# A change to a kernel

A Trainium2 kernel in Tile. Each change is traced through the code before it is run; then its result is given, and at the end why.

## The inputs

From the reference program:

~~~python
kernel_name = 'mk_prb_d1_jaxref_r2_013e1a'
_drawn_inputs = setup_inputs
def setup_inputs(seed: int=0):
    np.random.seed(seed)
    _w = jnp.asarray
    def _L0_attn_setup():
        import jax, jax.numpy as jnp
        import numpy as np
        H = 2048
        D = H // 4
        key = jax.random.key(seed)
        k1, k2, k3, k4, k5 = jax.random.split(key, 5)
        x = jax.random.normal(k1, (4, 2048, H), dtype=jnp.float32)
        s_in = 1.0 / np.sqrt(H)
        Wqkv = jax.random.normal(k2, (H, 3 * D), dtype=jnp.float32) * s_in
        bqkv = jax.random.normal(k3, (3 * D,), dtype=jnp.float32) * 0.01
        Wo = jax.random.normal(k4, (D, H), dtype=jnp.float32) * (1.0 / np.sqrt(D))
        bo = jax.random.normal(k5, (H,), dtype=jnp.float32) * 0.01
        return {'x': x, 'Wqkv': Wqkv, 'bqkv': bqkv, 'Wo': Wo, 'bo': bo}
    _L0_attn_in = _L0_attn_setup()
    def _L0_ffn_setup():
        import jax, jax.numpy as jnp
        import numpy as np
        IN_F = 2048
        OUT_F = 2048
        RANK = 8
        NUM_EXPERTS = 64
        TOP_K = 16
        ROUTER_DIM = 16
        ALPHA = 32
        SCALING = ALPHA / TOP_K
        BOTTLENECK = NUM_EXPERTS * RANK
        key = jax.random.key(seed)
        ks = jax.random.split(key, 5)
        x = jax.random.normal(ks[0], (4, 2048, IN_F), dtype=jnp.float32)
        bound_a = float(np.sqrt(6.0 / IN_F))
        A_w = jax.random.uniform(ks[1], (BOTTLENECK, IN_F), jnp.float32, -bound_a, bound_a)
        B_w = jax.random.normal(ks[2], (OUT_F, BOTTLENECK), dtype=jnp.float32) * 0.02
        Wq_w = jax.random.normal(ks[3], (ROUTER_DIM, IN_F), dtype=jnp.float32) * 0.02
        keys = jax.random.normal(ks[4], (NUM_EXPERTS, ROUTER_DIM), dtype=jnp.float32) * 0.01
        return {'x': x, 'A_w': A_w, 'B_w': B_w, 'Wq_w': Wq_w, 'keys': keys}
    _L0_ffn_in = _L0_ffn_setup()
    _d = {'L0_attn_x': _L0_attn_in['x'], 'L0_attn_Wqkv': _L0_attn_in['Wqkv'], 'L0_attn_bqkv': _L0_attn_in['bqkv'], 'L0_attn_Wo': _L0_attn_in['Wo'], 'L0_attn_bo': _L0_attn_in['bo'], 'L0_ffn_A_w': _L0_ffn_in['A_w'], 'L0_ffn_B_w': _L0_ffn_in['B_w'], 'L0_ffn_Wq_w': _L0_ffn_in['Wq_w'], 'L0_ffn_keys': _L0_ffn_in['keys']}
    _x0 = _d['L0_attn_x']
    _d['L0_attn_x'] = jax.random.normal(jax.random.fold_in(jax.random.key(seed), 1), (2, 2048, 2048), dtype=_x0.dtype)
    del _x0
    return _d
def setup_inputs(seed=0):
    import zlib
    import numpy as np
    out = dict(_drawn_inputs(seed))
    spreads = {}
    factors = {'L0_attn_bqkv': 5.802, 'L0_attn_bo': 5.737}
    for name, (base, spread) in spreads.items():
        noise = np.random.default_rng([zlib.crc32(name.encode()), seed]).standard_normal(out[name].shape)
        drawn = base * np.exp(spread * noise) if base else spread * noise
        out[name] = jnp.asarray(drawn.astype(out[name].dtype))
    for name, factor in factors.items():
        out[name] = (out[name] * factor).astype(out[name].dtype)
    return out
~~~

## The kernel

This version passes the check below. Parts that the changes do not touch are left out, as marked.

~~~python
from contextlib import ExitStack
import concourse.bass as bass
import concourse.tile as tile
from concourse import mybir
from concourse.masks import make_identity
from concourse._compat import with_exitstack
F32 = mybir.dt.float32
FR = mybir.dt.float32r
AF = mybir.ActivationFunctionType
ALU = mybir.AluOpType
AX = mybir.AxisListType
PSUM = bass.MemoryType.PSUM
# ... lines 13 to 16 left out
D = 512
ND = D // P
# ... lines 19 to 30 left out
class Ring:
    def __init__(self, pool, *tags):
        self.pool, self.tags, self.n = pool, tags, 0
    def __call__(self, shape, dtype, name):
        t = self.tags[self.n % len(self.tags)]
        self.n += 1
        n = 1
        for k in shape[1:]:
            n *= k
        whole = self.pool.tile([shape[0], n], dtype, name=name, tag=t, bufs=1)
        flat = whole[:, :n]
        if len(shape) == 2:
            return flat
        axes = [f"a{j}" for j in range(len(shape) - 1)]
        sizes = dict(zip(axes[1:], shape[2:]))
        return flat.rearrange(f"p ({' '.join(axes)}) -> p {' '.join(axes)}", **sizes)
PASSES = ((1, 0), (0, 1), (0, 0))
@with_exitstack
def attn_ffn_kernel(ctx: ExitStack, tc, x, xT, wq, wv, wob, bqk, bv, bo, keysT, out):
# ... lines 50 to 53 left out
    BPB = SEQ // T
# ... lines 55 to 58 left out
    const = ctx.enter_context(tc.tile_pool(name="const", bufs=1))
    sb = ctx.enter_context(tc.tile_pool(name="sb", bufs=1))
    psum = ctx.enter_context(tc.tile_pool(name="psum", bufs=1, space=PSUM))
    def big(*js):
        return Ring(sb, *(f"B{j}" for j in js))
    def wide(*js):
        return Ring(sb, *(f"G{j}" for j in js))
    def half(*js):
        return Ring(sb, *(f"H{j}" for j in js))
    def mid(*js):
        return Ring(sb, *(f"h{j}" for j in js))
    order = [(f"B{j}", 1024) for j in range(37)] + [(f"G{j}", 17 * 64) for j in range(10)]
    order += [(f"h{j}", 9 * 64) for j in range(4)] + [(f"H{j}", 512) for j in range(9)]
    for tag, words in order:
        sb.tile([P, words], F32, name=f"slot{tag}", tag=tag, bufs=1)
# ... lines 74 to 82 left out
    def behind(*keys):
        ctx_ = ExitStack()
        for k in keys:
            ctx_.enter_context(tc.issue_after(last[k].ins))
        return ctx_
# ... lines 88 to 91 left out
    def product(ps, st, mv, first, end):
        for n, (a_, b_) in enumerate(PASSES):
            last["pe"] = nc.tensor.matmul(
                ps, st(a_), mv(b_), start=first and n == 0, stop=end and n == 2
# ... lines 96 to 100 left out
    kp_d = [
        [dram.tile([P, 2, 2, 2, P], F32, name=f"kp_d{kb}_{n}") for n in range(7)] for kb in range(NB)
    ]
    v_d = [scratch(f"v_d{i}_", NT) for i in range(NB)]
    oz_d = [dram.tile([2, ND, P, T], F32, name=f"oz_d{i}") for i in range(NB)]
    sq_d = [[dram.tile([P, HC * P], F32, name=f"sq_d{k}_{fp}") for fp in range(NFP)] for k in range(4)]
    sv_d = [[dram.tile([P, HC // 2, VH], F32, name=f"sv_d{k}_{g}") for g in range(2)] for k in range(4)]
    tw_d = [[dram.tile([P, 2, 2, T], F32, name=f"tw_d{p}_{kk}") for kk in range(ND)] for p in range(2)]
# ... lines 109 to 117 left out
    r_xh = big(*range(22))
    r_xs = big(22, 23, 24)
    r_mb = big(25, 26)
    r_ev = big(27, 28, 29)
    r_xc = Ring(sb, "H7", "H8", "B30", "B31")
    r_wu = Ring(sb, "B34", "B35", "G8", "G9", "B36", "B32", "B33")
    r_wh = wide(0, 1, 2, 3, 4, 5, 6, 7)
    r_ws = mid(0, 1, 2, 3)
# ... lines 126 to 130 left out
    bv_sb = const.tile([P, ND], F32, name="bv_sb")
    kblk = const.tile([P, NT, NE], F32, name="kblk")
    bqk_sb = const.tile([P, 2 * ND], F32, name="bqk_sb")
# ... lines 134 to 143 left out
    def row_stats(mv, xs, parts, st):
        for xt in xs:
            for h in range(xt.shape[1] // 512):
                nc.vector.bn_stats(st[:, parts, :], xt[:, h * 512 : (h + 1) * 512])
                parts += 1
        if parts == 4:
            nc.vector.bn_aggr(mv, st)
        return parts
    def stats_steps(i, r, cols, out):
        v, tiles = {}, {}
        per = C // cols
        def load(k):
            if k < NT * per:
# ... lines 157 to 159 left out
                with behind("hi"):
                    nc.scalar.dma_start(tiles[k], x[r0 : r0 + P, c * cols : (c + 1) * cols])
        def rows(k):
            t, c = divmod(k, per)
            if k == 0:
                v["mv"] = const.tile([P, NT, 2], F32, name="mv", bufs=2)
                for n in range(len(r.tags) - 2):
                    load(n)
            if c == 0:
                v["st"] = const.tile([P, 4, 6], F32, name="st6", bufs=2)
                v["parts"] = 0
            load(k + len(r.tags) - 2)
            v["parts"] = row_stats(v["mv"][:, t, :], [tiles[k]], v["parts"], v["st"])
# ... lines 173 to 203 left out
    def weights(src, shape, eng=None, queue=None):
        ws = r_ws([P, *shape], F32, "ws")
        issued = (queue or nc.sync).dma_start(ws, src)
        if queue is None:
            last["sp"] = issued
# ... lines 209 to 214 left out
        at = 0 if h == 0 else VH - RD
# ... lines 216 to 233 left out
    def values(i, xn, steps):
        qr = router_in()
        for h in range(2):
            ps = [acc() for t in range(NT)]
            for c2 in range(NCH // 2):
                with behind(*(["ev"] if h == 1 and c2 else [])):
# ... lines 240 to 248 left out
                if h == 1:
                    with behind("sp", "pe", "dve"):
                        steps[c2]()
            flush()
            for t in range(NT):
                values_out(i, t, h, r_ev, qr, ps[t])
        return qr
    def first_block():
        xs0 = [r_xs, r_xs, r_xs] + [big(j) for j in range(16, 21)]
# ... lines 258 to 261 left out
        def load(t, cols):
# ... lines 263 to 270 left out
        def normal(t):
            st = const.tile([P, 4, 6], F32, name="st6", bufs=2)
            row_stats(mv[:, t, :], rows[t], 0, st)
# ... lines 274 to 286 left out
        def turn(t, g0=0, g1=NCH // 4):
            sl = slice(t * P, (t + 1) * P)
            for g in range(g0, g1):
# ... lines 290 to 294 left out
                for part in range(2):
                    for j in range(4):
                        hi, lo = (xn[4 * g + j][:, a, sl] for a in range(2))
                        pj = pt[:, j * P : (j + 1) * P]
                        if part == 0:
# ... lines 300 to 318 left out
        load(0, 512)
# ... lines 320 to 322 left out
        def pieces(n):
            with behind("row", "nm", "mul"):
# ... lines 325 to 330 left out
        load(1, 1024)
        ps = [acc() for t in range(NT)]
        for t in range(NT):
            if t + 1 < NT:
                with behind("row"):
                    normal(t + 1)
            if t == 0:
                pieces(6)
                load(2, 1024)
            for c2 in range(N2):
                if t + 1 < NT and c2 == 2:
                    scale(t + 1)
                if t == 0 and c2 == 4:
                    pieces(N2)
                    load(3, 1024)
                    constants()
                if t + 1 < NT and c2 == 6:
                    with behind("pe"):
# ... lines 349 to 351 left out
        for t in range(NT):
            values_out(0, t, 0, r_ev, qr, ps[t])
# ... lines 354 to 359 left out
        for t in range(NT):
            values_out(0, t, 1, r_ev, qr, ps[t])
# ... lines 362 to 415 left out
    def feature_out(i, f, ps, gx, u=None):
        kind, n = divmod(f, ND)
        if kind < 2:
            ev = r_ev([P, T], F32, "ev")
# ... lines 420 to 425 left out
        else:
            zt = r_ev([P, T], F32, "zt")
# ... lines 428 to 433 left out
    def ftile(i, f, xn, gx, then=None):
        ps = acc()
        kind, dc = divmod(f, ND)
        fh, n = divmod(dc, 2)
        whole = []
        for ch in range(2):
            w = r_wu([P, HC, P], F32, "wu")
            last["sp"] = nc.sync.dma_start(w.rearrange("p k f -> p (k f)"), wq[fh, ch, 2 * kind + n])
# ... lines 442 to 456 left out
    def four_sums(w00, w01, w10, w11, dst):
# ... lines 458 to 462 left out
        with behind("store"):
            for k, w in enumerate((w11, w00, w10, w01)):
# ... lines 465 to 477 left out
    PHASES = ("P1", "P2", "P6", "P5", "P3", "P7", "P4")
    WHERE = {"P1": (0, 0), "P2": (0, 1), "P4": (1, 1), "P5": 0, "P6": 1, "P7": 2, "P3": 3}
    GROUPS = ((10, 11, 12, 13), (16, 17, 18, 19), (20, 21, 0, 1), (2, 3, 4, 5))
    T_SLOTS = (14, 15, 30, 31, 22, 23, 24, 36, 34, 35, 32, 33)
    PAIRS = range(1, NB // 2)
    NCP = HC // 2
    xg, tsp, gfs, stat_steps = {}, {}, {}, {}
    ITEMS = {
        ph: ["V", *range(NFP)] if ph in ("P2", "P3") else [*range(NFP), "V"] for ph in PHASES
# ... lines 487 to 492 left out
    def fetch(n):
# ... lines 494 to 504 left out
        last["sp"] = nc.sync.dma_start(ws, src)
# ... lines 506 to 509 left out
    def x_steps(j, ch, a):
        n = 2 * ch + a
        at = {0: 0, 2: 1, 1: 2, 3: 3}[n]
        group = GROUPS[at if j % 2 else 3 - at]
        def load(cp):
            t = big(group[cp])([P, 2, T], F32, "xq")
# ... lines 516 to 519 left out
            )
            xg[j, ch, a, cp] = t
        def norm(cp):
            t, mb = xg[j, ch, a, cp], mbs[2 * j + a]
            nc.vector.tensor_tensor(t, t, mb[:, 0:1, :].to_broadcast([P, 2, T]), ALU.subtract)
            nc.vector.tensor_tensor(t, t, mb[:, 1:2, :].to_broadcast([P, 2, T]), ALU.mult)
        return (
            [lambda cp=cp: load(cp) for cp in range(NCP)],
            [lambda cp=cp: norm(cp) for cp in range(NCP)],
        )
    def split_steps(j, ph, ch, a):
        def one(cp):
            t = xg[j, ch, a, cp]
            hi, lo = (r_t([P, 2, T], FR, "t") for k in range(2))
            split_hi(hi, t)
            split_lo(lo, t, hi)
            tsp[j, ph, cp] = hi, lo
        return [lambda cp=cp: one(cp) for cp in range(NCP)]
    def sum_steps(j, eng, to, x0, x1, op):
        def one(cp):
            eng.tensor_tensor(xg[(j, *to, cp)], xg[(j, *x0, cp)], xg[(j, *x1, cp)], op)
        return [lambda cp=cp: one(cp) for cp in range(NCP)]
    def mixed(*lists):
        n = max(map(len, lists))
        return [
            st for k in range(n) for ls in lists
            for st in ls[k * len(ls) // n : (k + 1) * len(ls) // n]
        ]
    def beside(j, ph):
        b00, b01, b10, b11 = (0, 0), (0, 1), (1, 0), (1, 1)
        more = j + 1 in PAIRS
        s0, s1 = stat_steps.get(2 * j + 2), stat_steps.get(2 * j + 3)
        if ph == "P1":
            t3 = sum_steps(j, nc.vector, b01, b11, b01, ALU.subtract)
            n10, n01, n11 = x_steps(j, *b10), x_steps(j, *b01), x_steps(j, *b11)
            if j > PAIRS[0]:
                return [], mixed(split_steps(j, "P2", *b10), n01[1], n11[1], t3)
            return (
                [n10[0], n01[0], n11[0]],
                mixed(n10[1], split_steps(j, "P2", *b10)) + mixed(n01[1], n11[1]),
            )
        if ph == "P2":
            t3 = sum_steps(j, nc.vector, b01, b11, b01, ALU.subtract) if j == PAIRS[0] else []
            return [], mixed(
                t3, sum_steps(j, nc.vector, b00, b01, b00, ALU.add), split_steps(j, "P6", *b00)
            )
        if ph == "P6":
# ... lines 567 to 600 stand in the diff
        i0, i1 = 2 * j, 2 * j + 1
        if it == "V":
            t_of = [(t, p[:, :VH]) for t, p in enumerate(ps)]
            X_, Y_ = XV, YV
            if ph == "P1":
                X_[j] = r_xv([P, NT, VH], F32, "xv")
            if ph == "P5":
                Y_[j] = [r_yv([P, 2, VH], F32, "yv") for k in range(2)]
            x_at = lambda t: X_[j][:, t, :]
            y_at = lambda t: Y_[j][t // 2][:, t % 2, :]
        else:
            t_of = [(it, ps)]
            if ph == "P1" and it % 2 == 0:
                XU[j, it // 2] = r_xu([P, 2, T], F32, "xu")
            if ph == "P5" and it % 2 == 0:
                g = GROUPS[0 if j % 2 else 3]
                YU[j, it // 2] = big(g[it // 2])([P, 2, T], F32, "yu")
            x_at = lambda f: XU[j, f // 2][:, f % 2, :]
            y_at = lambda f: YU[j, f // 2][:, f % 2, :]
        def result(i, h, n, p, u):
            if it == "V":
                values_out(i, n, h, r_vs, qr, p, u)
            else:
                feature_out(i, ND * (n // 2) + 2 * h + n % 2, p, gx, u)
        if it == "V" and ph in ("P2", "P3"):
            for n, p in t_of:
                u = x_at(n) if ph == "P2" else y_at(n)
                nc.vector.tensor_tensor(qr[:, n, :RD], p[:, :RD], u[:, :RD], ALU.add)
        for n, p in t_of:
            if ph == "P1":
                nc.scalar.copy(x_at(n), p)
            elif ph == "P2":
                result(i0, 0, n, p, x_at(n))
            elif ph == "P6":
                nc.vector.tensor_tensor(x_at(n), x_at(n), p, ALU.add)
            elif ph == "P5":
                nc.vector.tensor_tensor(y_at(n), x_at(n), p, ALU.add)
            elif ph == "P3":
                result(i1, 0, n, p, y_at(n))
            elif ph == "P7":
                result(i1, 1, n, p, y_at(n))
                nc.vector.tensor_tensor(x_at(n), x_at(n), p, ALU.add)
            else:
                result(i0, 1, n, p, x_at(n))
    def phase(j, ph, n):
        loads, steps = beside(j, ph)
        if not loads or callable(loads[0]):
            loads = [loads]
        ops = [tsp[j, ph, cp] for cp in range(NCP)]
        qr, gx = None, {}
        i = 2 * j + (ph in ("P3", "P7"))
        for m, it in enumerate(ITEMS[ph]):
            with behind("sp"):
                for st in loads.pop(0) if loads else []:
                    st()
            ps = [acc() for t in range(NT)] if it == "V" else acc()
            for g in range(2 if it == "V" else 1):
                w = ready.pop(n)
                n += 1
                if it != "V":
                    for c in range(HC):
                        product(
                            ps, lambda a: w[a][:, c * P : (c + 1) * P],
                            lambda b: ops[c // 2][b][:, c % 2, :], c == 0, c == HC - 1,
                        )
                else:
                    for cc in range(HC // 2):
                        c = g * HC // 2 + cc
                        for t in range(NT):
                            sl = slice(t * P, (t + 1) * P)
                            product(
                                ps[t][:, :VH], lambda a: ops[c // 2][a][:, c % 2, sl],
                                lambda b: w[b][:, cc, :], c == 0, c == HC - 1,
                            )
                fetch(n + 1)
            flush()
            if it == "V" and ph in ("P2", "P3"):
                qr = router_in()
            if it == NFP - 2:
                if qr is not None:
                    with behind("pe"):
                        gfs[i] = gates(i, wk)
                h = ph in ("P7", "P4")
                gx = {2 * h + k: gate(gfs[i], 2 * h + k) for k in range(2)} if ph in ("P2", "P3", "P7", "P4") else {}
            phase_out(j, ph, it, ps, qr, gx)
            if qr is not None and it in (0, 1):
                with behind("pe"):
                    if it == 0:
                        qT = router(qr)
                    else:
                        wk = choose(qT)
            for st in steps[m * len(steps) // 7 : (m + 1) * len(steps) // 7]:
                with behind("sp", "pe", "dve"):
                    st()
        return n
# ... lines 696 to 702 stand in the diff
        def load():
            for h in range(2):
                v[h] = ks["R"]([P, T], F32, "kr")
                nc.sync.dma_start(v[h], k_d[kb][h][:, d, :])
        def quad(a, h):
            return v[h].rearrange("p (m a k) -> p a m k", m=2, a=2)[:, a]
        def out():
            if "out" in v:
                nc.sync.dma_start(*v.pop("out"))
        def one(step):
            a00, a01, a10, a11 = (quad(a, h) for a in range(2) for h in range(2))
            tt = nc.vector.tensor_tensor
            out()
            src = {"P1": a00, "P2": a01, "P4": a11, "P5": a11, "P7": a10, "P6": a00, "P3": a01}[step]
            if step == "P5":
                tt(a11, a10, a11, ALU.add)
            if step == "P7":
                tt(a10, a00, a10, ALU.subtract)
            if step == "P6":
                tt(a00, a11, a00, ALU.subtract)
            if step == "P3":
                tt(a01, a01, a00, ALU.subtract)
            st = ks["st"]([P, 2, 2, P], FR, "kst")
            split_hi(st[:, :, 0, :], src)
# ... lines 727 to 734 stand in the diff
            def load():
                for h in range(2):
                    for t in range(2):
                        v[h, t] = ring([P, T], F32, "qs")
                        nc.sync.dma_start(v[h, t], q_d[2 * j + t][h][:, d, :])
            def sums():
                tt(v[1, 1], v[1, 1], v[0, 1], ALU.subtract)
                tt(v[0, 1], v[0, 1], v[0, 0], ALU.subtract)
                tt(v[0, 0], v[1, 1], v[0, 0], ALU.add)
                tt(v[1, 0], v[1, 0], v[0, 0], ALU.subtract)
            def out():
# ... lines 746 to 752 stand in the diff
        if ORDER[n] in ("P4", "P5", "P6", "P7"):
            src = qs_d[j][{"P5": 0, "P6": 1, "P7": 2, "P4": 3}[ORDER[n]]]
        hi, lo = (r_qt([P, 2, T], FR, "qt") for k in range(2))
        nc.sync.dma_start(raw(lo), src)
        qop[j, n] = hi, lo
    def query_split(j, n):
        hi, lo = qop[j, n]
        split_hi(hi, raw(lo))
        split_lo(lo, raw(lo), hi)
    def query_ready(j, n):
        if n + 1 < 7:
            query_load(j, n + 1)
        query_split(j, n)
    def key_load(i):
        if 2 * i >= NPAIR * NKS * 7:
            return
        t = r_kt([P, 2, 2, 2, P], FR, "kt")
        for o in range(2):
            st, n = divmod(2 * i + o, 7)
            j, m = divmod(st, NKS)
            kb = j // 2 * BPB + m // 2
            last["sp"] = nc.sync.dma_start(raw(t[:, o]), kp_d[kb][n][:, m % 2])
            kop[2 * i + o] = t[:, o]
    xn, qr = first_block()
    tile_of = lambda fp, fh: ND * (fp // 2) + 2 * fh + fp % 2
    for i in range(2):
        if i:
            s2 = stats_steps(2, r_xs, 1024, mbs)
            qr = values(i, xn, s2)
        nxt, gx, held, vsum = None, {}, {}, None
        pairs = [(0, True), (1, False), (2, True), (3, False), (4, True), (5, False)]
        if i:
            pairs = [(1, True), (0, False), (3, True), (2, False), (5, True), (4, False)]
        order = [(fp, fh, summed) for fp, summed in pairs for fh in range(2)]
        todo = {}
        if i == 0:
            s1 = stats_steps(1, r_xs, 1024, mbs)
            todo = {3 + k: s1[2 * k : 2 * k + 2] for k in range(4)}
            todo |= {7: s1[8:9], 8: s1[9:]}
        else:
            s3, q = stats_steps(3, r_xs, 1024, mbs), x_steps(1, 0, 0)
            todo = {1 + k: s3[2 * k : 2 * k + 2] for k in range(4)}
            todo |= {0: s2[8:9], 5: s3[8:9] + q[1][:1], 6: s3[9:] + q[1][1:2], 7: q[1][2:]}
            todo[1] = s2[9:] + todo[1]
            todo[3] = q[0] + todo[3]
        for k, (fp, fh, summed) in enumerate(order):
            f = tile_of(fp, fh)
            with behind("pe"):
                if k == 1:
                    qT = router(qr)
                if k == 2:
                    wk = choose(qT)
                if k == 4:
                    gf = gates(i, wk)
            if f >= 2 * ND:
                gx[f - 2 * ND] = gate(gf, f - 2 * ND)
            with behind("sp", "pe", "store"):
                for st in todo.get(k, []):
                    st()
            if k == 3 * ND - 1 and i == 0:
                nxt = norm(1, mbs[1])
            if k == 8 and i:
                r_t = big(*T_SLOTS)
            if (i, k) in ((0, 6), (1, 2), (1, 6), (1, 10)):
                m = 0 if i == 0 else 1 + k // 4
                vsum = m, value_sums_in(m)
            held[fh] = ftile(i, f, xn, gx)
            if k >= 8 and i:
                split_steps(1, "P1", 0, 0)[k - 8]()
            if fh == 1 and summed:
                flat = lambda w: w.rearrange("p k f -> p (k f)")
                four_sums(*(flat(w) for w in held[0] + held[1]), lambda n: sq_d[n][fp])
            if fh == 1 and vsum:
                value_sums(*vsum)
                vsum = None
        xn = nxt
    r_ph = wide(0, 1, 2, 3, 4, 5)
    r_pw = wide(8, 9, 7)
    r_xr = half(6, 7, 8)
    r_xu = big(6, 7, 8)
    r_xv = wide(6)
    r_yv = mid(2, 3)
    r_vs = mid(0, 1)
    r_ev = big(27, 28, 29, 9)
    fetch(0)
    fetch(1)
    n = 0
    for b in range(4, NB):
        stat_steps[b] = stats_steps(b, r_xr, 512, mbs)
    for j in PAIRS:
        for ph in PHASES:
            if j == PAIRS[-1] and ph == "P4":
# ... lines 845 to 850 stand in the diff
    r_M = half(0, 1)
    r_mt = half(2)
    r_mq = half(3)
    r_mbc = half(4, 5)
    r_L = half(6)
    r_rl = half(7)
    r_ot = half(8)
    r_oo = mid(0, 1, 2)
    r_ll = mid(3)
# ... lines 860 to 866 stand in the diff
    onesr = const.tile([P, P], FR, name="onesr")
    nc.scalar.copy(onesr, ones)
    NQ = T // 32
    mr32 = const.tile([P, 32], F32, name="mr32")
    with behind("dve"):
        nc.vector.memset(mr32, 0.0)
    mrT = const.tile([P, 32], F32, name="mrT")
    mhl = const.tile([32 + NQ, 32], FR, name="mhl")
    with behind("dve"):
        nc.vector.memset(raw(mhl), 0.0)
    pick = const.tile([32 + NQ, NQ], F32, name="pick")
    with behind("dve"):
        nc.vector.tensor_tensor(
            pick, ident[: 32 + NQ, :NQ], ident[: 32 + NQ, 32 : 32 + NQ], ALU.add
        )
    def unit(blk, m):
        t = free.pop(0)
        tag_of[blk, m] = t
        S[blk, m] = Ring(sb, t)([P, 2, T], F32, "sp")
        return S[blk, m]
    def greatest(blk, m, a):
        u = S[blk, m]
        if m == 0:
            if a:
                M[blk] = r_M([P, T], F32, "M")
                nc.vector.tensor_tensor(M[blk], u[:, 0, :], u[:, 1, :], ALU.max)
        else:
            nc.vector.tensor_tensor(M[blk], M[blk], u[:, a, :], ALU.max)
    bank = {}
    def score(g):
        st, n = divmod(g, 7)
        j, m = divmod(st, NKS)
        b0, b1 = 2 * j, 2 * j + 1
        step = ORDER[n]
        more = step == "P2"
        ps = bank["P1"] if more else acc()
        bank[step] = ps
        k, q = kop.pop(g), qop[j, n]
        for d in range(2):
            for i, (a, c) in enumerate(PASSES):
                last["pe"] = nc.tensor.matmul(
                    ps, k[:, a, d, :], q[c][:, d, :],
                    start=not more and d == 0 and i == 0, stop=d == 1 and i == 2,
                    skip_group_check=more,
                )
        tt = nc.vector.tensor_tensor
        if step == "P1":
# ... lines 914 to 917 left out
        elif step == "P2":
            nc.scalar.copy(u[:, 0, :], ps)
        elif step == "P5":
            tt(unit(b1, m)[:, 1, :], u[:, 1, :], ps, ALU.add)
            greatest(b0, m, 0)
        elif step == "P3":
            tt(v[:, 0, :], v[:, 1, :], ps, ALU.add)
            greatest(b1, m, 0)
        elif step == "P7":
# ... lines 927 to 929 left out
        elif step == "P4":
# ... lines 931 to 953 left out
    def spread(blk):
        pm = misc()
        nc.tensor.matmul(
            pm, onesr[: 32 + NQ], M[blk].rearrange("p a i -> p (a i)"), start=True, stop=True
        )
        mbc[blk] = r_mbc([P, T], F32, "mbc")
        nc.scalar.copy(mbc[blk], pm)
    blocks = [2 * j + t for j in range(NPAIR) for t in (1, 0)]
    def soft(c):
# ... lines 963 to 979 left out
        elif k > 1:
# ... lines 981 to 988 left out
    def load_v(c):
# ... lines 990 to 993 left out
        last["sp"] = nc.sync.dma_start(raw(vt), v_d[blk // BPB * BPB + k // NT][k % NT])
    def weigh(n):
        c, d = divmod(n, ND)
# ... lines 997 to 1007 left out
        if k == NK - 2 and d == 2:
            lh, ll = lsum[blk]
            with behind("pe"):
# ... lines 1011 to 1015 left out
        if k == NK - 1 and d == ND - 1:
            for d in range(ND):
# ... lines 1018 to 1021 left out
    STEPS = ("P1", "P2", "P6", "P5", "P3", "P7", "P4")
# ... lines 1023 to 1027 left out
    def combos(p, kk):
        v = {}
        tt = nc.vector.tensor_tensor
        def load():
            for h in range(2):
                for c in range(2):
                    v[h, c] = r_tp([P, T], F32, "tp")
                    nc.sync.dma_start(v[h, c], wob[:, h * ND + kk, 2 * p + c, :])
        def sums():
            tt(v[0, 0], v[0, 1], v[0, 0], ALU.subtract)
            tt(v[0, 1], v[1, 1], v[0, 1], ALU.subtract)
            tt(v[1, 1], v[1, 1], v[0, 0], ALU.subtract)
            tt(v[1, 0], v[1, 1], v[1, 0], ALU.subtract)
        def out():
            for at, (a, b) in zip(((0, 0), (1, 1), (1, 0), (0, 1)), ((0, 0), (0, 1), (1, 0), (1, 1))):
                nc.sync.dma_start(tw_d[p][kk][:, a, b, :], v[at])
        return [load, sums, out]
    def moving(p, step, kk):
        small = p == 1 and (2 * STEPS.index(step) + kk // 2) % 4 > 1
        def load():
            n = 2 * p
            if small:
                ws = tw[p, step, kk] = [r_wo1([P, T], F32, "wo") for k in range(2)]
            else:
                ws = tw[p, step, kk] = r_wo([P, 2, T], F32, "wo")
                ws = [ws[:, k, :] for k in range(2)] if step not in ("P1", "P2", "P3") else ws
            if step in ("P1", "P2", "P3"):
                k0, c = {"P1": (kk, n), "P2": (ND + kk, n), "P3": (ND + kk, n + 1)}[step]
                if small:
                    for k in range(2):
                        nc.sync.dma_start(ws[k], wob[:, k0 + k, c, :])
                else:
                    nc.sync.dma_start(ws, wob[:, k0 : k0 + 2, c, :])
            else:
                a, b = {"P5": (0, 0), "P6": (0, 1), "P4": (1, 0), "P7": (1, 1)}[step]
                for k in range(2):
                    nc.sync.dma_start(ws[k], tw_d[p][kk + k][:, a, b, :])
        def split():
            ws = tw[p, step, kk]
            hi, lo = (r_tm[STEPS.index(step)]([P, 2, T], FR, "wb") for k in range(2))
            if small:
                for k in range(2):
                    split_hi(hi[:, k, :], ws[k])
                    split_lo(lo[:, k, :], ws[k], hi[:, k, :])
            else:
                split_hi(hi, ws)
                split_lo(lo, ws, hi)
            for k in range(2):
                tw[p, step, kk + k] = hi[:, k, :], lo[:, k, :]
        return load, split
    def load_x(g):
        j, h = divmod(g, NH)
        for a, b in ((0, 0), (0, 1), (1, 0), (1, 1)):
            t = r_x([P, ND, TH], F32, "xz")
# ... lines 1082 to 1085 left out
    def sums(q, step):
        g = q % (NB // 2 * NH)
        x = {(a, b): X[g, a, b] for a in range(2) for b in range(2)}
        if step == "P2":
            X[g, "S1"] = r_x([P, ND, TH], F32, "xz")
# ... lines 1091 to 1094 left out
        if step == "P3":
            nc.vector.tensor_tensor(x[0, 1], x[0, 1], x[0, 0], ALU.subtract)
    def split(q, step):
        g = q % (NB // 2 * NH)
        src = {
            "P1": (0, 0), "P2": (0, 1), "P6": (0, 0), "P3": (0, 1), "P7": (1, 0), "P4": (1, 1),
        }.get(step)
        src = X[(g, *src)] if src else X[g, "S1"]
        hi, lo = (r_s([P, ND, TH], FR, "s") for a in range(2))
# ... lines 1104 to 1129 left out
    def multiply(q, step, t, ps=None):
        p = q // (NB // 2 * NH)
        sl = slice(t * P, (t + 1) * P)
        more = ps is not None
        ps = ps if more else acc()
        for kk in range(ND):
            st, mv = S_[q, step], tw[p, step, kk]
            for n, (a_, b_) in enumerate(PASSES):
                nc.tensor.matmul(
                    ps, st[a_][:, kk, sl], mv[b_],
                    start=not more and kk == 0 and n == 0, stop=kk == ND - 1 and n == 2,
                    skip_group_check=more,
                )
        return ps
    def combine(q, step, t, ps):
        if step == "P1":
            if t == 0:
                uv[0] = r_u([P, NA, T], F32, "u")
            u = U[q, t] = uv[0][:, t, :]
            last["act"] = nc.scalar.copy(u, ps)
            return
        u = U[q, t]
        if step == "P2":
            finish(q, t, 0, 0, ps)
        elif step == "P6":
            nc.vector.tensor_tensor(u, u, ps, ALU.add)
        elif step == "P5":
            if t == 0:
                uv[1] = r_u([P, NA, T], F32, "u")
            v = uv[1][:, t, :]
            nc.vector.tensor_tensor(v, u, ps, ALU.add)
            for a in range(2):
                nc.gpsimd.tensor_tensor(xo[q, t, a, 1], xo[q, t, a, 1], v, ALU.add)
        elif step == "P3":
            finish(q, t, 0, 1, ps)
        elif step == "P7":
            nc.vector.tensor_tensor(u, u, ps, ALU.add)
            nc.gpsimd.tensor_tensor(xo[q, t, 1, 0], xo[q, t, 1, 0], u, ALU.add)
            finish(q, t, 1, 1, ps)
        elif step == "P4":
            finish(q, t, 1, 0, ps, ALU.subtract)
    NG = NB // 2 * NH
    uv = {}
    jobs = [(q, step) for q in range(2 * NG) for step in STEPS]
    def ahead(n):
        if n >= len(jobs):
            return
        q, step = jobs[n]
        if step == "P1":
            load_x(q % NG)
        sums(q, step)
        if step != "P6" or q == 0:
            if step == "P5" and q:
                split(q, "P6")
            split(q, step)
    NG1 = NKS * 7
    NW = 2 * NK * ND
    total = NPAIR * NG1
    begin = [NG1 * (j + 1) + (9 if j in (0, NPAIR - 1) else 5) for j in range(NPAIR)]
    for i in range(4):
        key_load(i)
    side = {}
# ... lines 1192 to 1211 stand in the diff
    for g in range(begin[-1]):
        if g < total:
            score(g)
            if g % 2:
                key_load(g // 2 + 4)
        j, n = divmod(g, NG1)
        for st in side.get(g, []):
# ... lines 1219 to 1229 stand in the diff
            if begin[i] <= g < begin[i + 1]:
                to = NW * i + NW * (g + 1 - begin[i]) // (begin[i + 1] - begin[i])
                while done < to:
                    weigh(done)
                    done += 1
    kt_, qt_ = list(r_kt.tags), list(r_qt.tags)
    a_, b_ = ([tag_of[blk, m] for m in range(NKS)] for blk in blocks[-2:])
    sp_ = [t for t in free if t not in a_]
    ph_, vt2_ = list(r_ph.tags), list(r_vt.tags)
    assert len(sp_) == 3
    def slots_of(*tags):
        return Ring(sb, *tags)
    r_wo = slots_of(*kt_[:2])
    r_wo1 = mid(0, 1, 2, 3)
    r_x = slots_of(*a_[:6])
    r_s = slots_of(*kt_[2:], *sp_[:2], a_[6])
    r_u = slots_of(a_[7], *b_[:2])
    r_bo = slots_of(sp_[2], vt2_[3])
# ... lines 1248 to 1262 stand in the diff
            ahead(c // 4 - 5)
    more = [moving(1, step, kk) for step in STEPS for kk in range(0, ND, 2)]
    at = [-3, -2, -1, 0, 1, 2, 2, 3, 4, 5, 6, 7, 7, 8, 9, 10, 11]
    for q in range(2 * NG):
        p = q // NG
        for t in range(NA):
            residual(q, t, 0, 0)
        bank = {}
        for n, step in enumerate(STEPS):
            if q == 0 and 1 <= n <= 3:
                for kk in range(0, ND, 2):
                    for part in moving(0, STEPS[n + 3], kk):
                        part()
            if n < 3:
                for t in range(NA):
                    residual(q, t, *((0, 1), (1, 1), (1, 0))[n])
            for t in range(NA):
                ps = multiply(q, step, t, bank.get(t) if step == "P2" else None)
                if step == "P1":
                    bank[t] = ps
                combine(q, step, t, ps)
            ahead(7 * q + n + 3)
            if q == NG - 1 and n == 0:
                load_bo(1)
            while at and at[0] <= n + 7 * q - 7 * (NG - 1):
                at.pop(0)
                k = 14 - len(at)
                if k > 0:
                    with behind("act"):
                        more[k - 1][1]()
                if k < 12:
                    more[k + 2][0]()
def kernel(**inputs):
    import numpy as np
    import concourse.bacc as bacc
    from concourse.bass_utils import run_bass_kernel_spmd
    x = np.ascontiguousarray(inputs["L0_attn_x"]).reshape(-1, C)
    ntok = x.shape[0]
    wqkv = np.asarray(inputs["L0_attn_Wqkv"])
    bqkv = np.asarray(inputs["L0_attn_bqkv"])
    a_t = np.asarray(inputs["L0_ffn_A_w"]).T
    b_t = np.asarray(inputs["L0_ffn_B_w"]).T
    wq_t = np.asarray(inputs["L0_ffn_Wq_w"]).T
    stat = np.concatenate([wqkv[:, : 2 * D], a_t], axis=1)
    stat = stat.reshape(2, NCH // 2, P, 3, 2, 2, P).transpose(4, 0, 3, 5, 2, 1, 6)
    stat = stat.reshape(2, 2, 6, P, NCH // 2 * P)
# ... lines 1309 to 1312 left out
    ob = ob.reshape(P, 2 * ND, C // T, T)
    data = {
# ... lines 1315 to 1319 left out
        "bqk": bqkv[: 2 * D].reshape(2 * ND, P).T,
        "bv": bqkv[2 * D :].reshape(ND, P).T,
# ... lines 1322 to 1332 left out
~~~

## The check

Each version is built for the chip and then run in the instruction-level simulator with its race detector on. The run must end, and the outputs must be finite and agree with the reference within bounds. A version can fail by a data race, a semaphore race, a deadlock, NaN or inf, wrong values, a read of memory that it has not written, or a refusal by the build. The simulator fills memory that was never written with NaN and refuses most reads of bytes that still belong to an earlier tile. Tile gives a tile its slot at its first write; tiles of one tag take their slots in the order in which the code first writes them, while other ready work may be reordered; a deadlock over slots is found when the kernel is built.

## Change 1, to the kernel above

~~~diff
--- before.py
+++ after.py
@@ -567,34 +567,36 @@
             return [], mixed(
                 sum_steps(j, nc.vector, b10, b10, b00, ALU.subtract),
                 sum_steps(j, nc.vector, b00, b11, b00, ALU.subtract), split_steps(j, "P5", *b00),
-                s0[:-2] if more else key_steps(0, 0) + key_steps(0, 1) + key_steps(1, 0),
+                s0[:-2] if more else key_list(0, 3),
             )
         if ph == "P5":
             if more:
                 steps = mixed(split_steps(j, "P3", *b11), s1[:-2])
                 return [], s0[-2:-1] + steps[:6] + s0[-1:] + steps[6:]
-            return [], mixed(
-                split_steps(j, "P3", *b11),
-                [st for m in range(3, 8) for st in key_steps(m // 2, m % 2)],
-            )
+            return [], mixed(split_steps(j, "P3", *b11), key_list(3, 5))
         if ph == "P3":
             if more:
                 n = x_steps(j + 1, *b00)
                 steps = mixed(split_steps(j, "P7", *b01), n[1][:2])
                 return n[0], s1[-2:-1] + steps[:3] + s1[-1:] + steps[3:]
-            return [], mixed(split_steps(j, "P7", *b01), query_steps(0, big(*GROUPS[3])))
+            return [], mixed(
+                split_steps(j, "P7", *b01), query_steps(0, big(*GROUPS[3]), (0,))
+            )
         if ph == "P7":
             if more:
                 n = x_steps(j + 1, *b10)
                 return n[0], mixed(split_steps(j, "P4", *b10), n[1][:2])
-            return [], mixed(split_steps(j, "P4", *b10), query_steps(1, big(*GROUPS[2])))
+            return [], mixed(
+                split_steps(j, "P4", *b10), query_steps(0, big(*GROUPS[3]), (1,)), key_list(5, 7)
+            )
         if more:
             return x_steps(j + 1, *b01)[0] + x_steps(j + 1, *b11)[0], mixed(
                 x_steps(j + 1, *b00)[1][2:], split_steps(j + 1, "P1", *b00)[:2],
             ) + mixed(split_steps(j + 1, "P1", *b00)[2:], x_steps(j + 1, *b10)[1][2:])
-        ks["st"] = big(18, 19)
+        ks["st"] = Ring(sb, "H6", "B18", "B19")
         return [], [lambda: query_load(0, 0)] + mixed(
-            [lambda n=n: query_ready(0, n) for n in range(7)], key_steps(4, 0) + key_steps(4, 1)
+            [lambda n=n: query_ready(0, n) for n in range(7)],
+            key_list(7, 8, False) + query_steps(1, mid(0, 1, 2, 3)),
         )
     XU, YU, XV, YV = {}, {}, {}, {}
     def phase_out(j, ph, it, ps, qr, gx):
@@ -696,7 +698,7 @@
     ORDER = ("P1", "P6", "P2", "P5", "P3", "P7", "P4")
     NPAIR = NB // 2
     NKS = NK // 2
-    ks = {"R": big(25, 26), "st": big(27, 28, 29, 9)}
+    ks = {"R": Ring(sb, "B25", "B26", "H7", "H8"), "st": big(27, 28, 29, 9)}
     qop, kop = {}, {}
     def key_steps(kb, d):
         v = {}
@@ -727,8 +729,20 @@
             split_lo(st[:, :, 1, :], src, st[:, :, 0, :])
             v["out"] = kp_d[kb][ORDER.index(step)][:, :, :, d, :], raw(st)
         steps = ("P1", "P2", "P4", "P5", "P7", "P6", "P3")
-        return [load] + [lambda step=step: one(step) for step in steps] + [out]
-    def query_steps(j, ring):
+        return load, [lambda step=step: one(step) for step in steps] + [out]
+    KEYS = {}
+    def key_list(a, b, more=True):
+        for k in range(a, b + 1):
+            if k not in KEYS:
+                KEYS[k] = key_steps(k // 2, k % 2)
+        steps = [KEYS[a][0]] if a == 0 else []
+        for k in range(a, b):
+            ops = list(KEYS[k][1])
+            if k + 1 < b or more:
+                ops.insert(3, KEYS[k + 1][0])
+            steps += ops
+        return steps
+    def query_steps(j, ring, ds=(0, 1)):
         def steps(d):
             v = {}
             tt = nc.vector.tensor_tensor
@@ -746,7 +760,7 @@
                 for k, at in enumerate(((0, 1), (0, 0), (1, 1), (1, 0))):
                     nc.sync.dma_start(qs_d[j][k][:, d, :], v[at])
             return [load, sums, out]
-        return steps(0) + steps(1)
+        return [st for d in ds for st in steps(d)]
     def query_load(j, n):
         h, t = {"P1": (0, 0), "P2": (1, 0), "P3": (1, 1)}.get(ORDER[n], (0, 0))
         src = q_d[2 * j + t][h]
@@ -845,6 +859,7 @@
                 sA, sB, sC, sD = GROUPS
                 r_qt = big(*sC, *sD, *sA, *sB)
                 r_kt = big(*T_SLOTS[:3], 25, 26)
+                r_vs = r_ev
             n = phase(j, ph, n)
     flush()
     free = [f"B{j}" for j in (*T_SLOTS[3:], 27, 28, 29, 9, 6, 7, 8)] + ["G7", "G8", "G6"]
@@ -860,7 +875,7 @@
     r_tp = mid(0, 1, 2, 3)
     r_ph = wide(0, 1, 2)
     r_vt = wide(3, 4, 5, 9)
-    ks = {"R": mid(0, 1), "st": wide(0, 1, 2, 3, 4, 5)}
+    ks = {"R": mid(0, 1, 2, 3), "st": wide(0, 1, 2, 3, 4, 5)}
     S, tag_of, mbc, pt_, M, L, av, rl_, vt_, lsum = {}, {}, {}, {}, {}, {}, {}, {}, {}, {}
     ones = mid(2)([P, P], F32, "ones")
     nc.vector.memset(ones, 1.0)
@@ -1192,20 +1207,32 @@
     def deal(g, steps, every=1):
         for k, st in enumerate(steps):
             side.setdefault(g + k * every, []).append(st)
-    for n, (kb, d) in enumerate(((5, 0), (5, 1), (6, 0), (6, 1))):
-        deal(2 + 11 * n, key_steps(kb, d))
+    def keys(k, g, load):
+        first, steps = key_steps(k // 2, k % 2)
+        deal(load, [first])
+        deal(g, steps)
+    def spaced(g, steps):
+        for k, st in enumerate(steps):
+            deal(g + (0, 3, 4)[k % 3] + 5 * (k // 3), [st])
+    for n in range(4):
+        keys(8 + n, 3 + 11 * n, 11 * n - 3 if n else 0)
     def small_ring():
-        ks["st"] = mid(2, 3)
-    deal(NG1 + 10, [small_ring] + key_steps(7, 0) + key_steps(7, 1))
-    deal(NG1 + 38, query_steps(2, r_tp), 2)
-    deal(2 * NG1 + 7, query_steps(3, r_tp), 2)
-    slots = [NG1 + 51, *(2 * NG1 + k for k in (20, 37, 43, 49)), *(3 * NG1 + k for k in (7, 13, 19))]
+        ks["R"], ks["st"] = mid(0, 1), mid(2, 3)
+    deal(NG1 + 2, [small_ring])
+    for n, g in ((12, NG1 + 6), (13, NG1 + 18), (14, NG1 + 49), (15, 2 * NG1 + 10)):
+        keys(n, g, g - 3)
+    spaced(NG1 + 36, query_steps(2, r_tp))
+    spaced(2 * NG1 + 19, query_steps(3, r_tp))
+    slots = [2 * NG1 + k for k in (35, 40, 45)] + [3 * NG1 + k for k in (7, 12, 17, 22, 35)]
     for k, g in enumerate(slots):
-        deal(g, combos(k // ND, k % ND), 2)
+        spaced(g, combos(k // ND, k % ND))
     for j in range(1, NPAIR):
-        deal(NG1 * j - 14, [lambda j=j: query_load(j, 0), lambda j=j: query_split(j, 0)], 4)
+        deal(NG1 * j - 14, [lambda j=j: query_load(j, 0), lambda j=j: query_split(j, 0)], 5)
         for n in range(1, 7):
-            deal(NG1 * j - 7 + n, [lambda j=j, n=n: query_load(j, n), lambda j=j, n=n: query_split(j, n)], 3)
+            deal(
+                NG1 * j - 7 + n, [lambda j=j, n=n: query_load(j, n), lambda j=j, n=n: query_split(j, n)],
+                5 if j == 1 else 3,
+            )
     deal(begin[0] - 8, [lambda c=c: load_v(c) for c in range(3)])
     deal(begin[0] - 3, [lambda c=c: soft(c) for c in range(2)])
     done = 0
@@ -1219,11 +1246,11 @@
             with behind("sp"):
                 st()
         if j and j <= NPAIR:
-            if n == 1:
+            if n == 2:
                 maxes(2 * j - 2)
-            if n in (0, 2):
+            if n in (1, 4):
                 with behind("pe"):
-                    spread(2 * j - 1 - n // 2)
+                    spread(2 * j - 1 - n // 4)
         if n == NG1 - 2 and j < NPAIR:
             maxes(2 * j + 1)
         for i in range(NPAIR - 1):
@@ -1248,15 +1275,20 @@
     slots = [*qt_, *b_[2:], *ph_, *vt2_[:3]]
     r_tm = [slots_of(*slots[4 * n : 4 * n + 4]) for n in range(len(STEPS))]
     r_xo = half(0, 1, 2, 3, 4, 5, 6, 7)
+    half_of = {}
     while done < NW * NPAIR:
         weigh(done)
         done += 1
         c, d = divmod(done - NW * (NPAIR - 1), ND)
-        if d == 0 and c in (2, 6, 10, 14):
-            for kk in range(0, ND, 2):
-                with behind("sp"):
-                    for st in moving(0, STEPS[c // 4], kk):
-                        st()
+        if d == 0 and 1 <= c <= 18:
+            k, part = (c - 1) // 2, (c - 1) % 2
+            if part == 0:
+                if k < 8:
+                    half_of[k] = moving(0, STEPS[k // 2], 2 * (k % 2))
+                    with behind("sp"):
+                        half_of[k][0]()
+            elif k:
+                half_of[k - 1][1]()
         if d == 0 and c == 18:
             load_bo(0)
         if d == 0 and c in (20, 24, 28):
~~~

### Trace

1. Hunks, in order.
   - `beside`, P6/P5: key steps come from `key_list(0,3)` and `key_list(3,5)`.
   - P3/P7: query sums of pair 0 are split by d, both in B2..B5. `key_list(5,7)` enters P7.
   - P4: the `kst` ring is H6, B18, B19. `key_list(7,8,False)` and `query_steps(1, mid(0,1,2,3))` enter.
   - `ks["R"]` becomes B25, B26, H7, H8. `key_steps` returns its load apart. `query_steps` takes `ds`.
   - In last P4, `r_vs = r_ev`.
   - Score loop: R is h0..h3, `small_ring` moves, and keys, queries, combos, `maxes` and `spread` get new times.
   - Tail: `moving` load and split are dealt separately.

2. Sizes. With x of 2x2048x2048 and T=512: NB=8, BPB=4, NPAIR=4, NK=16, NKS=8, NG1=56, NW=128. PAIRS is 1..3. `kr` is [P,512], which fits H (512 words), h (576) and B (1024). `kst` is 2*2*128=512 words and fits H6.

3. Are all keys covered once? `key_list(0,3)` gives load 0, then ops 0, 1, 2 with loads 1, 2, 3 inserted at index 3. Then (3,5) gives ops 3, 4 with loads 4, 5; (5,7) gives ops 5, 6 with loads 6, 7; (7,8,False) gives ops 7. Entry 8 is created but never run. Keys 8..15 are made anew by `keys(8 + n, ...)` and the 12..15 loop. Coverage is complete.

4. Does a key load overwrite a live key? Key 0 uses B25/B26, key 1 H7/H8, key 2 B25/B26. Load 2 sits inside key 1's ops, after key 0's last op. The norms reading B25/B26 (`mbs`) end in P1 of j=3. `r_xr` (H6..H8) serves statistics, which pair 3 does not run. This closes.

5. Groups at j=3 (odd): b00 in GROUPS[0], b10 in [1], b01 in [2], b11 in [3] = B2..B5. b11 is last read by `split_steps(j, "P3", *b11)` in P5, so query sums in B2..B5 during P3 and P7 are free to start. `r_qt` runs 20,21,0,1,2,3,4,5,10..13,16..19. Query (0,n) takes two slots each and ends at B16/B17, so `kst` on B18/B19 in P4 meets only the later (1,0).

6. h0..h3 in P4. h2/h3 held `YV`, last read in P7's "V" item. h0/h1 held `r_vs` tiles of that same item. The first P4 steps run after P4's first `flush()`, so stores left over are already issued. P4's own values go through `values_out(i, n, h, r_vs, ...)`, and `r_vs = r_ev` moves them to B27, B28, B29, B9. The name is a closure variable assigned in the enclosing function, so `phase_out` sees it.

7. P7 now runs key ops with `ks["st"]` = B27, B28, B29, B9, the same tags as `r_ev`, while `feature_out` also writes. P6 and P5 had no `feature_out`. Can a pending `kst` lose its slot? There are 25 steps, dealt at 0,3,7,10,14,17,21,25. Keys 0..4 used 35 tiles, so P7 takes B9, B27, B28 in item 0, and the B28 tile's store is issued only by the next `one`, in item 1. If `r_ev` gives one tile per feature, its count is a multiple of 4 at P7, so item 1 takes B28 in between. The code thus straddles.

8. Is the straddle stale data or a cycle? A slot is given at first write, and the earlier tile's release depends on all its accessors, including the later-coded store. The new `ev` write waits for that store. The store is on `nc.sync` and is behind `last["sp"]`, the fetch of item 1, coded before `phase_out`. The `pe` and `dve` edges bind only instructions on those engines. The store reads a tile written in item 0. No printed line makes it wait on the new `ev`, and ready work may be reordered, so it can go first.

9. The reverse case: the B27 `kst` of item 0 may wait for item 0's `ev` store, coded at the next `flush()`. That store needs only `ev`. The bodies of `flush`, `fetch` and `feature_out` are left out, so a hidden edge cannot be excluded. No cycle shows.

10. Score loop keys: key 8 load g=0, ops 3..10; key 9 load 8, ops 14..21; key 11 ops 36..43. G3..G5 go to `load_v` at 57..59. `ones` in h2 is copied to `onesr` before the loop; h3/h2 are first reloaded at g=8. `small_ring` is at 58, before key 12's load at 59. Key 15 ends at 129; kb 7 is first scored at 112+42=154. These are in time.

11. Outputs share h0..h3 (`r_oo`, `r_ll`). begin = 65, 117, 173, 233. Weigh 58..63 of each block falls at g 88-90, 114-116, 142-144, 170-172, 200-202 and 230-232.
    - Keys: 59..69, 71..81, 102..112, 119..129.
    - Queries: 92..101, 131..140.
    - Combos: 147..161, 175..194, 203..207.
    
    None straddles an output.

12. Queries of pair 1: (1,0) loads at 42 and splits at 47. (1,n) loads at 49+n, after (0,n-1)'s last score at 48+n, and splits at 54+n, before its score at 56+n. Closed.

13. `spread` moves from n=0 to 1. The soft lead appears to be 2 (`soft(c) for c in range(2)`), so soft(32) comes with weigh c=30, whose n=120 falls at g=114 in window 0. The second window puts it at floor(128*53/56)=121, g=169, exactly the g of the next `spread`, which is coded earlier in that trip. Tight, but defined. The other `spread` at n=4 follows `maxes` at 2 and precedes new M tiles at n=5 and 6, because `greatest(...,1)` comes with P7 and P4. The alternation of spread, maxes, spread is kept.

14. Tail: odd c=1..15 load k=0..7; even c=4..18 split k-1=0..7. `r_wo` has two slots; load 2 (c=5) follows split 0 (c=4). All four steps P1, P2, P6, P5 are ready before q=0. The remaining three are made at n=1..3. `moving(0,...)` with P6/P5 reads `tw_d`, last stored at g=207.

15. Weighing. Every live range closes except the P7 tag sharing. It is ordered by tile releases; its risk is a slot cycle through unseen lines. The riskiest new access is the late store of `kst` from B28, closed by its store depending only on `last["sp"]` and its own writes. The forecast is a pass, with deadlock as the main alternative.

Verdict before the run: it passes the check (chance of passing: 73 in 100).

### Result

The version passed the check. It also gave the right result on a Trainium2 chip.

## Why change 1 passed

A near version deadlocked:

~~~text
DeadlockException: Deadlock detected!
Tile qs_12259 (needed by I-12260, InstDMACopy from kernel.py::753) is waiting for a slot of tag 'B17' of pool 'sb' (bufs=1); all of that tag's slots are held by qt_12136.
Tile qt_12135 (needed by I-12269, InstTensorCopy from kernel.py::89) is waiting for a slot of tag 'B16' of pool 'sb' (bufs=1); all of that tag's slots are held by qs_12257.
Tile kt_12434 (needed by I-12435, InstDMACopy from kernel.py::788) is waiting for a slot of tag 'B25' of pool 'sb' (bufs=1); all of that tag's slots are held by kt_12299.
[cut]
~~~

From that version to this one:

~~~diff
--- before.py
+++ after.py
@@ -594,8 +594,8 @@
                 x_steps(j + 1, *b00)[1][2:], split_steps(j + 1, "P1", *b00)[:2],
             ) + mixed(split_steps(j + 1, "P1", *b00)[2:], x_steps(j + 1, *b10)[1][2:])
-        ks["st"] = Ring(sb, "B18", "B19", "H6")
+        ks["st"] = Ring(sb, "H6", "B18", "B19")
         return [], [lambda: query_load(0, 0)] + mixed(
             [lambda n=n: query_ready(0, n) for n in range(7)],
-            key_list(7, 8, False) + query_steps(1, big(*GROUPS[1])),
+            key_list(7, 8, False) + query_steps(1, mid(0, 1, 2, 3)),
         )
     XU, YU, XV, YV = {}, {}, {}, {}
~~~

The easiest place to break is the interleaving in last-pair P4. A query operand's two tiles are first written at different times: `lo` by the load `dma_start(raw(lo), src)`, `hi` only by `split_hi`. Query (0,6) takes the 13th and 14th tags of `r_qt`, so `hi` is B16 and `lo` is B17.

`mixed` makes 14 rounds, counted here from 0. Round 11 runs `query_ready(0, 5)`, which loads (0,6) into B17, then the d=1 load of `query_steps(1, ...)`. `query_ready(0, 6)`, with the split, comes in round 13.

In the near version that load used `big(*GROUPS[1])`, B16 to B19. The message names the cycle: a `qs` holds B16 and the next `qs` needs B17, held by `qt_12136`. That tile is freed only after its split, which needs `qt_12135` on B16. The rule stated under the check, that a slot is taken at first write, and the one in step 8, that its release depends on all the tile's accessors, agree with the message.

`query_steps(1, mid(0, 1, 2, 3))` takes these tiles off the `qt` tags. The other line that differs, the order of the `kst` ring, concerns tiles that the printed part of the message does not name. `r_vs = r_ev` keeps P4's "V" output off h0 and h1. P4 has 22 steps, dealt at 0, 3, 6, 9, 12, 15, 18, 22, so the d=0 `qs` tiles are loaded in item 4 and stored in item 5, before that output, and the d=1 tiles are loaded in item 6, after it. Whether the version would also pass with `r_vs` still on h0/h1 was not run. `YV` on h2/h3 was last read in P7.

The trace in hindsight. None of them is false. Step 6 decides the place that matters: it frees h0 to h3 after P7's "V" item and sees `r_vs = r_ev` move P4's values away. Step 5 does not notice that (0,6)'s `hi` and `lo` are first written at different times. Step 15 therefore ranks the B28 sharing in P7 as the riskiest, which is not what the near run exposed. Steps 7 to 9 rested on left-out `flush` and `feature_out`, and step 13 on left-out P7 and P4 branches of `score` and on an assumed `soft` lead. The result settles that none of these produces a slot cycle or a wrong value that the check sees.

To carry over. When steps that allocate from rings are interleaved anew, list for each pair of tiles when each half is first written, and check that no other ring takes the second half's tag between the two.
